# A change to a kernel

A Trainium2 kernel in raw Bass. Each change is traced through the code before it is run; then its result is given, and at the end why.

## The inputs

From the reference program:

~~~python
kernel_name = 'mk_gnn_resnorm_d4_gnn_r64_9af2a5'
~~~

The reference program's inputs, by name, type and shape:

~~~text
x: float32 [10000, 512]
src: int32 [2500]
dst: int32 [2500]
edge_attr_20: float32 [2500, 20]
edge_attr_4: float32 [2500, 4]
edge_attr_64: float32 [2500, 64]
edge_weight: float32 [2500]
L0_gnn_W1: float32 [1088, 512]
L0_gnn_b1: float32 [512]
L0_gnn_W2: float32 [512, 512]
L0_gnn_b2: float32 [512]
L0_gnn_W3: float32 [1024, 512]
L0_gnn_b3: float32 [512]
L0_gnn_W4: float32 [512, 512]
L0_gnn_b4: float32 [512]
L0_gnn_gamma: float32 [512]
L0_gnn_beta: float32 [512]
L1_gnn_W_l: float32 [512, 512]
L1_gnn_b_l: float32 [512]
L1_gnn_W_r: float32 [512, 512]
L1_gnn_gamma: float32 [512]
L1_gnn_beta: float32 [512]
L2_gnn_w_in2f_s: float32 [128, 32]
L2_gnn_w_in2f_v: float32 [128, 32]
L2_gnn_W1: float32 [20, 32]
L2_gnn_b1: float32 [32]
L2_gnn_W2: float32 [32, 192]
L2_gnn_b2: float32 [192]
L2_gnn_w_f2o1_s: float32 [64, 128]
L2_gnn_w_f2o1_v: float32 [64, 128]
L2_gnn_w_f2o2_s: float32 [128, 128]
L2_gnn_w_f2o2_v: float32 [128, 128]
L3_gnn_W: float32 [512, 1536]
~~~

## The kernel

This version passes the check below. Parts that the changes do not touch are left out, as marked.

~~~python
from contextlib import ExitStack, contextmanager
import numpy as np
import concourse.bass as bass
from concourse import mybir
F32 = mybir.dt.float32
I32 = mybir.dt.int32
ALU = mybir.AluOpType
ACT = mybir.ActivationFunctionType
AX_X = mybir.AxisListType.X
P = 128
N = 10000
D = 512
KB = D // P
E = 2500
EDGE_TILES = -(-E // P)
LAST_START = E - P
OVERLAP = (EDGE_TILES - 1) * P - LAST_START
ROWS = 10240
NODE_TILES = ROWS // P
# ... lines 20 to 23 left out
F = 32
B = 128
HEADS = 8
HD = D // HEADS
ATT = D + HEADS
LN_EPS = 1e-5
# ... lines 30 to 33 left out
def at_rows(index_column):
    return bass.IndirectOffsetOnAxis(ap=index_column, axis=0)
# ... lines 36 to 71 left out
        block = ctx.enter_context(nc.Block())
# ... lines 73 to 218 left out
        bias = sb("bias", [P, 2, KB])
        attrT = sb("attrT", [EDGE64, EDGE_TILES * P])
        x_in = sb("x_in", [P, 2, 2, D])
# ... lines 222 to 228 left out
        p_T = [ps(f"p_T{i}", [P, D]) for i in range(2)]
# ... lines 230 to 234 left out
        turned, turned_out = sem("turned"), sem("turned_out")
# ... lines 236 to 250 left out
        block = ctx.enter_context(nc.Block())
# ... lines 252 to 269 left out
            def gather(t):
                if t >= 2:
                    pool.wait_ge(turned, 2 * (t - 1))
                for s in range(2):
                    pool.indirect_dma_start(
                        x_in[:, t % 2, s, :], None, k.x[:, :],
                        at_rows(k.index[:, s, t:t + 1])).then_inc(gathered[t % 2], 16)
# ... lines 277 to 308 left out
            def turn(t):
                pe.wait_ge(gathered[t % 2], 32 * (t // 2 + 1))
                for s in range(2):
                    if 2 * t + s >= 2:
                        pe.wait_ge(turned_out, 2 * t + s - 1)
                    for c in range(KB):
                        last = pe.transpose(p_T[s][:, c * P:(c + 1) * P], x_in[:, t % 2, s, c * P:(c + 1) * P],
                                            k.ident[:, :])
                    last.then_inc(turned, 1)
# ... lines 318 to 366 left out
            def turn_out(t):
                for s in range(2):
                    g = t // GROUP
                    act.wait_ge(turned, 2 * t + s + 1)
                    if g >= 2:
                        act.wait_ge(pre, chunk[0, g - 2, GROUP - 1] + 1)
                    nc.scalar.activation(xT[:, g % 2, s, :, (t % GROUP) * P:(t % GROUP + 1) * P],
                                         p_T[s][:, :].rearrange("p (c e) -> p c e", c=KB), ACT.Copy
                                         ).then_inc(turned_out, 1)
# ... lines 376 to 434 left out
def phase(nc, prefix):
    sems = []
    with ExitStack() as ctx:
        def sem(name):
            sems.append(nc.alloc_semaphore(prefix + name))
            return sems[-1]
        yield (lambda name, shape, dt=F32: ctx.enter_context(nc.sbuf_tensor(prefix + name, shape, dt)),
               lambda name, shape: ctx.enter_context(nc.psum_tensor(prefix + name, shape, F32)), sem)
    nc.clear_and_free_semaphores(sems)
    nc.all_engine_barrier()
def row_scale(pool, k, var, mean, tmp, rstd, shift, done, base, norms=1):
    factor, add = (1.0, LN_EPS) if norms == 1 else (1.0 + LN_EPS + LN_EPS ** 2, LN_EPS ** 3)
    nc = k.nc
    pool.sem_inc(k.passed_pool, 1)
    nc.gpsimd.tensor_scalar(tmp, var, factor, add, ALU.mult, ALU.add).then_inc(done, 1)
    pool.wait_ge(done, base + 1)
    nc.gpsimd.tensor_tensor(rstd, tmp, k.minus_half[:, 0:1], ALU.pow).then_inc(done, 1)
    pool.wait_ge(done, base + 2)
    pool.sem_inc(k.passed_pool, 1)
    nc.gpsimd.tensor_scalar(shift, mean, rstd, -1.0, ALU.mult, ALU.mult).then_inc(done, 1)
def dense_phase(nc, k):
    with phase(nc, "d_") as (sb, ps, sem), ExitStack() as ctx:
        two = lambda name, shape=(P, D): [sb(f"{name}{i}", list(shape)) for i in range(2)]
        xT, x, z, h, den, rec, u, uT = (two("xT", (P, KB, P)), two("x"), two("z"), two("h"),
                                        two("den"), two("rec"), two("u"), two("uT", (P, KB, P)))
        xb, y, yn, yg, xbeta, zz, x1, x1T, p_row, p_sq = (
            two("xb"), two("y"), two("yn"), two("yg"), two("xbeta"), two("zz"), two("x1"),
            two("x1T", (P, KB, P)), two("p"), two("psq"))
        stats, mv, small = two("stats", (P, 2, 6)), two("mv", (P, 2, 2)), two("small", (P, 2, 4))
# ... lines 464 to 466 left out
        xT_in, x_in, z_in, x1_out, p_out = ([sem(f"{n}{i}") for i in range(2)]
                                            for n in ("xT_in", "x_in", "z_in", "x1_out", "p_out"))
        h_pre, h_done, exp_done, den_done, rec_done, step_done, u_done, u_turned, uT_done = (
            sem(n) for n in ("h_pre", "h_done", "exp", "den", "rec", "step", "u", "u_turned", "uT"))
        o_done, xb_done, y_done, st_done, mv_done, sc_done, yn_done, xbeta_done, yg_done, zz_done = (
            sem(n) for n in ("o", "xb", "y", "st", "mv", "sc", "yn", "xbeta", "yg", "zz"))
# ... lines 473 to 475 left out
        DEPTH, PEELED = 5, 8
        def run(eng, stages):
            def turn(i, par):
                for lag, f in stages:
                    if not isinstance(i, int) or 0 <= i - lag < NODE_TILES:
                        f(i - lag, (par - lag) % 2)
            for i in range(PEELED):
                turn(i, i % 2)
            with eng.Fori(PEELED, NODE_TILES - 2, 2) as i:
                turn(i, 0)
                turn(i + 1, 1)
            for i in range(NODE_TILES - 2, NODE_TILES + DEPTH):
                turn(i, i % 2)
        def landed(i, par):
            return 16 * (i // 2 + 1) if isinstance(i, int) else (i + (2 - par)) * 8
        def rows(table, i):
            return table[bass.ds(i * P, P), :]
        block = ctx.enter_context(nc.Block())
# ... lines 494 to 496 left out
            def load(i, b):
                if not isinstance(i, int) or i >= 2:
                    sp.wait_ge(h_pre, i - 1)
                sp.dma_start(xT[b][:, :, :], k.xT[bass.ds(i * P, P), :].rearrange("p (c n) -> p c n", c=KB)
                             ).then_inc(xT_in[b], 16)
                if not isinstance(i, int) or i >= 2:
                    sp.wait_ge(h_done, i - 1)
                sp.dma_start(z[b][:, :], rows(k.sum0, i)).then_inc(z_in[b], 16)
# ... lines 505 to 530 left out
            def first(i):
                return isinstance(i, int) and i < 2
# ... lines 533 to 562 left out
        def _(act):
# ... lines 564 to 591 left out
            def normalise_x1(i, b):
# ... lines 593 to 596 left out
                nc.scalar.activation(x1[b][:, :], zz[b][:, :], ACT.Identity, bias=small[b][:, 1, 2:3],
                                     scale=small[b][:, 1, 1:2]).then_inc(x1_done, 1)
# ... lines 599 to 608 left out
        def _(dve):
            first = lambda i: isinstance(i, int) and i < 2
# ... lines 611 to 667 left out
        def _(pool):
            first = lambda i: isinstance(i, int) and i < 2
# ... lines 670 to 703 left out
def aggregate_phase(nc, k):
    with phase(nc, "a_") as (sb, ps, sem), ExitStack() as ctx:
# ... lines 706 to 712 left out
        p_T, p_A, p_S = ([ps(f"p_{n}{i}", [P, D]) for i in range(2)] for n in "TAS")
        p_sum, p_sq = ps("p_sum", [P, D]), ps("p_sq", [P, D])
        x_in, new_in = [sem(f"x_in{i}") for i in range(4)], [sem(f"new_in{i}") for i in range(4)]
        old_in, w_in, turned, turned_out, a_done, a_out, s_done, s_out, scattered = (
# ... lines 717 to 719 left out
        block = ctx.enter_context(nc.Block())
        @block.sync
        def _(sp):
            sp.dma_start(wl[:, :, :], k.L1_Wl.rearrange("(c p) n -> p c n", p=P)).then_inc(w_in, 16)
            for out, r in ((gamma, k.L1_gamma), (beta, k.L1_beta), (bl, k.L1_bl)):
                sp.dma_start(out[:, :], r.rearrange("(a n) -> a n", a=1).to_broadcast([P, D])).then_inc(w_in, 16)
# ... lines 726 to 752 left out
        def _(pe):
            def turn(t):
                pe.wait_ge(x_in[t % 4], 16 * (t // 4 + 1))
                if t >= 2:
                    pe.wait_ge(turned_out, t - 1)
                for c in range(KB):
                    last = nc.tensor.transpose(p_T[t % 2][:, c * P:(c + 1) * P],
                                               k.src_rows_sb[:, t, c * P:(c + 1) * P], k.ident[:, :])
                last.then_inc(turned, 1)
# ... lines 762 to 769 left out
            for t in range(EDGE_TILES):
# ... lines 771 to 775 left out
                for c in range(KB):
                    last = nc.tensor.matmul(p_A[t % 2][:, :], xT[t % 2][:, c, :], wl[:, c, :],
# ... lines 778 to 784 left out
            for t in range(EDGE_TILES):
                pe.wait_ge(share_done, t + 1)
                pe.wait_ge(both_done, 2 * t + 2)
                last = t == EDGE_TILES - 1
# ... lines 789 to 792 left out
        def _(act):
            def turn_out(t):
                act.wait_ge(turned, t + 1)
                if t >= 2:
                    act.wait_ge(a_done, t - 1)
                nc.scalar.activation(xT[t % 2][:, :, :], p_T[t % 2][:, :].rearrange("p (c n) -> p c n", c=KB),
                                     ACT.Copy).then_inc(turned_out, 1)
# ... lines 800 to 817 left out
        def _(dve):
            for t in range(EDGE_TILES):
# ... lines 820 to 832 left out
                nc.vector.tensor_tensor(both[t % 2][:, :], both[t % 2][:, :], old[:, t, :], ALU.mult
# ... lines 834 to 841 left out
            step(nc.vector.tensor_scalar(mean[:, :], p_sum[:, :], 1.0 / N, None, ALU.mult))
            step(nc.vector.tensor_tensor(tmp[:, :], mean[:, :], mean[:, :], ALU.mult))
            step(nc.vector.scalar_tensor_tensor(out=var[:, :], in0=p_sq[:, :], scalar=1.0 / N, in1=tmp[:, :],
                                                op0=ALU.mult, op1=ALU.subtract))
            step(nc.vector.tensor_scalar(var[:, :], var[:, :], 0.0, LN_EPS, ALU.max, ALU.add))
            dve.wait_ge(power_done, 2)
            step(nc.vector.tensor_tensor(k.bn_scale[:, :], tmp[:, :], gamma[:, :], ALU.mult))
            step(nc.vector.tensor_tensor(mean[:, :], mean[:, :], bl[:, :], ALU.add))
# ... lines 850 to 941 stand in the diff
        ws, wv = sb("ws", [P, F]), sb("wv", [P, F])
        other = [sb(f"other{i}", [P, D]) for i in range(4)]
        a, y, featT = ([sb(f"{n}{i}", [P, D]) for i in range(2)] for n in ("a", "y", "featT"))
        stats, mv, small = ([sb(f"{n}{i}", [P, w]) for i in range(2)] for n, w in (("stats", 6), ("mv", 2), ("small", 4)))
        edge, part, tile_sum = ([sb(f"{n}{i}", [P, w]) for i in range(2)]
                                for n, w in (("edge", 8 * F), ("part", 3 * F), ("tile_sum", 8 * F)))
        p_T, p_F, p_S = ([ps(f"p_{n}{i}", [P, D]) for i in range(2)] for n in "TFS")
        w_in = sem("w_in")
        other_in = [sem(f"other_in{i}") for i in range(4)]
        scaled, shifted, leaky, y_done, st, mv_done, sc, x2_done = (
            sem(n) for n in ("scaled", "shifted", "leaky", "y", "st", "mv", "sc", "x2"))
        turned, turned_out, feat, s_part, v_part, dot, edge_done, s_done, s_out, scattered = (
            sem(n) for n in ("turned", "turned_out", "feat", "s_part", "v_part", "dot", "edge", "s_done", "s_out", "scat"))
# ... lines 955 to 960 left out
        block = ctx.enter_context(nc.Block())
        @block.sync
        def _(sp):
            sp.dma_start(ws[:, :], k.L2_ws).then_inc(w_in, 16)
            sp.dma_start(wv[:, :], k.L2_wv).then_inc(w_in, 16)
        @block.gpsimd
        def _(pool):
            def gather(u):
                if u >= 4:
                    pool.wait_ge(y_done if u - 4 < T else scaled, u - 3)
                table, side = (k.x1, 1) if u < T else (k.p, 0)
                pool.indirect_dma_start(other[u % 4][:, :], None, table[:, :],
                                        at_rows(k.index[:, side, u % T:u % T + 1])).then_inc(other_in[u % 4], 16)
            def scale(u):
                if u >= T:
                    pool.wait_ge(other_in[u % 4], 16 * (u // 4 + 1))
                if u >= 2:
                    pool.wait_ge(y_done, u - 1)
                nc.gpsimd.tensor_tensor(a[u % 2][:, :], p_of(u), k.bn_scale[:, :], ALU.mult).then_inc(scaled, 1)
            def row(u):
                b = u % 2
                pool.wait_ge(mv_done, u + 1)
                if u >= 2:
                    pool.wait_ge(x2_done, u - 1)
                row_scale(pool, k, mv[b][:, 1:2], mv[b][:, 0:1], small[b][:, 0:1], small[b][:, 1:2],
                          small[b][:, 2:3], sc, 3 * u)
# ... lines 987 to 1005 left out
        def _(dve):
            def norm(u):
# ... lines 1008 to 1052 left out
        def _(act):
            def x2_row(u):
                b = u % 2
                act.wait_ge(sc, 3 * u + 3)
                nc.scalar.activation(x2_of(u), y[b][:, :], ACT.Identity, bias=small[b][:, 2:3],
                                     scale=small[b][:, 1:2]).then_inc(x2_done, 1)
            def turn_out(t):
                act.wait_ge(turned, t + 1)
                if t >= 2:
                    act.wait_ge(feat, t - 1)
                nc.scalar.activation(featT[t % 2][:, :], p_T[t % 2][:, :], ACT.Copy).then_inc(turned_out, 1)
# ... lines 1064 to 1076 left out
        def _(pe):
            def turn(t):
                pe.wait_ge(x2_done, t + 1)
                if t >= 2:
                    pe.wait_ge(turned_out, t - 1)
                x2 = k.dst_rows_sb[:, t, :]
                vector = x2[:, B:].rearrange("p (b c) -> p c b", c=3)
                for c in range(4):
                    last = nc.tensor.transpose(p_T[t % 2][:, c * P:(c + 1) * P],
                                               x2[:, 0:B] if c == 0 else vector[:, c - 1, :], k.ident[:, :])
                last.then_inc(turned, 1)
            def features(t):
                pe.wait_ge(turned_out, t + 1)
                if t >= 2:
                    pe.wait_ge(edge_done, t - 1)
                for c in range(4):
                    last = nc.tensor.matmul(p_F[t % 2][:, c * F:(c + 1) * F], featT[t % 2][:, c * P:(c + 1) * P],
                                            (ws if c == 0 else wv)[:, :], start=True, stop=True)
                last.then_inc(feat, 1)
            def tile_sums(t):
# ... lines 1097 to 1101 left out
                nc.tensor.matmul(p_S[t % 2][:, 0:8 * F], k.same_src[:, t, :], edge[t % 2][:, :], start=True, stop=True
                                 ).then_inc(s_done, 1)
            pe.wait_ge(w_in, 32)
            for u in range(T + 3):
                if u < T:
                    turn(u)
                if 1 <= u <= T:
                    features(u - 1)
                if 0 <= u - 2 < T:
                    tile_sums(u - 2)
def equivariant_phase(nc, k):
    with phase(nc, "q_") as (sb, ps, sem), ExitStack() as ctx:
        U, BATCH = 2 * EDGE_TILES, 4
        NB = U // BATCH
        w1s, w1v, w2s, w2v = sb("w1s", [2 * F, B]), sb("w1v", [2 * F, B]), sb("w2s", [B, B]), sb("w2v", [B, B])
        sums = [sb(f"sums{i}", [P, 8 * F]) for i in range(4)]
        sumT = [sb(f"sumT{i}", [2 * F, 4, P]) for i in range(2)]
        outT = [sb(f"outT{i}", [P, BATCH, D]) for i in range(2)]
        mag, low, logs, pos = (sb(n, [P, BATCH, B]) for n in ("mag", "low", "logs", "pos"))
        y = [sb(f"y{i}", [P, D]) for i in range(2)]
        stats, mv, small = ([sb(f"{n}{i}", [P, w]) for i in range(2)] for n, w in (("stats", 6), ("mv", 2), ("small", 4)))
        p_T = [ps(f"p_T{i}", [2 * F, 4, P]) for i in range(2)]
        p_O, p_R = ([ps(f"p_{n}{i}", [P, D]) for i in range(2)] for n in "OR")
        w_in = sem("w_in")
        sums_in = [sem(f"sums_in{i}") for i in range(4)]
        turned, turned_out, first_done, first_out, act_steps, pos_done, ssp_done, second_done = (
            sem(n) for n in ("turned", "turned_out", "first", "first_out", "act", "pos", "ssp", "second"))
        y_s, y_done, st, mv_done, sc, x3_done = (sem(n) for n in ("y_s", "y", "st", "mv", "sc", "x3"))
        def rows_of(u):
            return (k.src_rows_sb, k.dst_rows_sb)[u % 2][:, u // 2, :]
        block = ctx.enter_context(nc.Block())
        @block.sync
# ... lines 1134 to 1139 stand in the diff
                if u >= 4:
                    pool.wait_ge(turned, u - 3)
                pool.indirect_dma_start(sums[u % 4][:, :], None, k.sum2[:, :],
                                        at_rows(k.index[:, u % 2, u // 2:u // 2 + 1])).then_inc(sums_in[u % 4], 16)
            def row(u):
                b = u % 2
                pool.wait_ge(mv_done, u + 1)
                if u >= 2:
# ... lines 1148 to 1174 stand in the diff
                    nc.tensor.matmul(p_O[b][:, 0:P], w1s[:, :], sumT[b][:, 0, :], start=True, stop=True)
                    nc.tensor.matmul(p_O[b][:, P:D], w1v[:, :], sumT[b][:, 1:4, :].rearrange("k c n -> k (c n)"),
                                     start=True, stop=True).then_inc(first_done, 1)
            def second(n):
                for u in range(BATCH * n, BATCH * (n + 1)):
                    b = u % 2
                    pe.wait_ge(ssp_done, n + 1)
                    if u >= 2:
                        pe.wait_ge(y_done, u - 1)
                    for c in range(4):
# ... lines 1185 to 1190 stand in the diff
                if n:
# ... lines 1192 to 1206 stand in the diff
                        nc.scalar.activation(outT[n % 2][:, u % BATCH, :], p_O[b][:, :], ACT.Copy,
                                             scale=(2 * F) ** -0.5).then_inc(first_out, 1)
                    act.wait_ge(first_out, BATCH * (n + 1))
                    if n:
                        act.wait_ge(ssp_done, n)
                    for out, in_, func, bias, scale in (
# ... lines 1213 to 1215 left out
                        nc.scalar.activation(out, in_, func, bias=bias, scale=scale).then_inc(act_steps, 1)
                        steps += 1
                        act.wait_ge(act_steps, steps)
                if n:
                    for u in range(BATCH * (n - 1), BATCH * n):
                        b = u % 2
# ... lines 1222 to 1227 stand in the diff
                if n < NB:
                    dve.wait_ge(first_out, BATCH * (n + 1))
                    nc.vector.tensor_scalar(pos[:, :, :], outT[n % 2][:, :, 0:B], 0.0, None, ALU.max
# ... lines 1231 to 1233 left out
                    nc.vector.scalar_tensor_tensor(out=outT[n % 2][:, :, 0:B], in0=logs[:, :, :], scalar=-LOG2,
                                                   in1=pos[:, :, :], op0=ALU.add, op1=ALU.add).then_inc(ssp_done, 1)
                    dve.wait_ge(ssp_done, n + 1)
                if n:
                    for u in range(BATCH * (n - 1), BATCH * n):
# ... lines 1239 to 1243 left out
                        nc.vector.scalar_tensor_tensor(out=y[b][:, 0:B], in0=p_R[b][:, 0:B], scalar=inv,
                                                       in1=x2[:, 0:B], op0=ALU.mult, op1=ALU.add).then_inc(y_s, 1)
                        nc.vector.scalar_tensor_tensor(
                            out=y[b][:, B:D].rearrange("p (d c) -> p c d", c=3),
                            in0=p_R[b][:, B:D].rearrange("p (c d) -> p c d", c=3), scalar=inv,
                            in1=x2[:, B:D].rearrange("p (d c) -> p c d", c=3), op0=ALU.mult, op1=ALU.add
                            ).then_inc(y_done, 1)
                        dve.wait_ge(y_s, u + 1)
                        dve.wait_ge(y_done, u + 1)
                        nc.vector.bn_stats(stats[b][:, :], y[b][:, :]).then_inc(st, 1)
                        dve.wait_ge(st, u + 1)
# ... lines 1255 to 1263 stand in the diff
        prod = sb("prod", [P, D])
        diag = sb("diag", [HEADS, HEADS, P])
        away = [sb(f"away{i}", [P, P]) for i in range(2)]
        cand = sb("cand", [P, HEADS, P])
        tile_max, known = ([sb(f"{n}{i}", [P, HEADS]) for i in range(2)] for n in ("tile_max", "known"))
        p_T = [ps(f"p_T{i}", [P, D]) for i in range(2)]
        p_q, p_k, p_w = ps("p_q", [P, D]), ps("p_k", [P, D]), ps("p_w", [HEADS, P])
        p_all = ps("p_all", [P, HEADS, P])
        w_in, known_in, max_gone = sem("w_in"), sem("known_in"), sem("max_gone")
        turned, turned_out, q_done, k_done, q_out, prod_done, aw_done, aw_turned, diag_done, spread = (
            sem(n) for n in ("turned", "turned_out", "q_done", "k_done", "q_out", "prod", "aw", "aw_turned", "diag", "spread"))
        away_done, cand_done, tile_max_done, merged = (sem(n) for n in ("away", "cand", "tile_max", "merged"))
        block = ctx.enter_context(nc.Block())
        @block.sync
# ... lines 1278 to 1283 stand in the diff
            def turn(t):
                for s, rows in enumerate((k.src_rows_sb, k.dst_rows_sb)):
                    if t >= 1:
                        pe.wait_ge(turned_out, 2 * t - 1 + s)
                    for c in range(KB):
                        last = nc.tensor.transpose(p_T[s][:, c * P:(c + 1) * P], rows[:, t, c * P:(c + 1) * P],
                                                   k.ident[:, :])
                    last.then_inc(turned, 1)
            def scores(t):
# ... lines 1293 to 1295 left out
                nc.tensor.transpose(p_w[:, :], k.scores[:, t, :], k.ident[:, :]).then_inc(aw_turned, 1)
            def spread_scores(t):
# ... lines 1298 to 1300 left out
                for half in range(2):
                    hs = slice(half * HEADS // 2, (half + 1) * HEADS // 2)
                    last = nc.tensor.matmul(p_all[:, hs, :], k.ones[0:HEADS, :], diag[:, hs, :], start=True, stop=True)
                last.then_inc(spread, 1)
            turn(0)
            pe.wait_ge(w_in, 32)
            for t in range(T + 1):
                if t < T:
                    pe.wait_ge(turned_out, 2 * t + 2)
                    if t:
                        pe.wait_ge(q_out, t)
                    for c in range(KB):
                        last = nc.tensor.matmul(p_q[:, :], srcT[t % 2][:, c, :], wqk[:, c, 0:D],
                                                start=(c == 0), stop=(c == KB - 1))
                    last.then_inc(q_done, 1)
                if t:
                    scores(t - 1)
                if t < T:
# ... lines 1319 to 1322 left out
                    for c in range(KB):
                        last = nc.tensor.matmul(p_k[:, :], k.dst_rows_sb[:, t, c * P:(c + 1) * P], wqk[:, c, D:2 * D],
                                                start=(c == 0), stop=(c == KB - 1))
                    last.then_inc(k_done, 1)
# ... lines 1327 to 1329 left out
        def _(act):
            def turn_out(t):
                act.wait_ge(turned, 2 * t + 1)
                if t >= 2:
                    act.wait_ge(q_done, t - 1)
                nc.scalar.activation(srcT[t % 2][:, :, :], p_T[0][:, :].rearrange("p (c n) -> p c n", c=KB), ACT.Copy
                                     ).then_inc(turned_out, 1)
                act.wait_ge(turned, 2 * t + 2)
                nc.scalar.activation(k.dst_rows_sb[:, t, :], p_T[1][:, :], ACT.Copy).then_inc(turned_out, 1)
            turn_out(0)
            for t in range(T):
# ... lines 1341 to 1343 left out
                nc.scalar.activation(away[t % 2][:, :], same, ACT.Copy, bias=-BIG, scale=BIG).then_inc(away_done, 1)
                act.wait_ge(q_done, t + 1)
                if t >= 2:
                    act.wait_ge(prod_done, t - 1)
# ... lines 1348 to 1353 stand in the diff
                dve.wait_ge(known_in, 16 * (t + 1))
                nc.vector.tensor_tensor(known[t % 2][:, :], known[t % 2][:, :], tile_max[t % 2][:, :], ALU.max
                                        ).then_inc(merged, 1)
            def tile_maximum(t):
# ... lines 1358 to 1361 left out
                nc.vector.tensor_tensor(cand[:, :, :], p_all[:, :, :],
                                        away[t % 2][:, :].rearrange("p (a e) -> p a e", a=1)
                                        .to_broadcast([P, HEADS, P]), ALU.add).then_inc(cand_done, 1)
# ... lines 1365 to 1369 left out
            for t in range(T + 1):
                if t < T:
# ... lines 1372 to 1375 left out
                    nc.vector.tensor_tensor(prod[:, :], p_k[:, :], q[t % 2][:, :], ALU.mult).then_inc(prod_done, 1)
                    dve.wait_ge(prod_done, t + 1)
                    nc.vector.tensor_reduce(k.scores[:, t, :], prod[:, :].rearrange("p (h f) -> p h f", h=HEADS), AX_X,
                                            ALU.add).then_inc(aw_done, 1)
# ... lines 1380 to 1382 left out
                if t < T:
                    dve.wait_ge(aw_turned, t + 1)
                    if t:
                        dve.wait_ge(spread, t)
                    nc.vector.tensor_tensor(
# ... lines 1388 to 1393 stand in the diff
                if t:
# ... lines 1395 to 1400 stand in the diff
            pool.wait_ge(max_gone, 16 * T)
def values_phase(nc, k):
    with phase(nc, "v_") as (sb, ps, sem), ExitStack() as ctx:
        T = EDGE_TILES
        top = sb("top", [P, T, HEADS])
# ... lines 1406 to 1416 stand in the diff
                if t >= 4:
                    pool.wait_ge(top_in[t % 4], 16 * (t // 4))
# ... lines 1419 to 1429 stand in the diff
            def tile_sums(t):
                pe.wait_ge(both_done, t + 1)
                pe.wait_ge(weights_in, t + 1)
# ... lines 1433 to 1437 left out
            for t in range(T):
                if t >= 2:
                    pe.wait_ge(both_done, t - 1)
                for c in range(KB):
                    last = nc.tensor.matmul(p_v[t % 2][:, :], k.dst_rows_sb[:, t, c * P:(c + 1) * P], k.wv[:, c, :],
                                            start=(c == 0), stop=(c == KB - 1))
                last.then_inc(v_done, 1)
# ... lines 1445 to 1448 left out
        def _(dve):
# ... lines 1450 to 1452 left out
            for t in range(T):
# ... lines 1454 to 1458 left out
                nc.vector.tensor_tensor(
                    both[t % 2][:, 0:D].rearrange("p (h f) -> p h f", h=HEADS),
# ... lines 1461 to 1466 stand in the diff
                act.wait_ge(less, t + 1)
                nc.scalar.activation(weight[:, t, :], top[:, t, :], ACT.Exp).then_inc(weighed, 1)
            for t in range(T):
                act.wait_ge(s_done, t + 1)
                if t >= 2:
# ... lines 1472 to 1477 stand in the diff
        sums = [sb(f"sums{i}", [P, ATT]) for i in range(4)]
        inv = [sb(f"inv{i}", [P, HEADS]) for i in range(2)]
        y, out = ([sb(f"{n}{i}", [P, D]) for i in range(2)] for n in ("y", "out"))
        stats, mv, small = ([sb(f"{n}{i}", [P, w]) for i in range(2)] for n, w in (("stats", 6), ("mv", 2), ("small", 4)))
        sums_in = [sem(f"sums_in{i}") for i in range(4)]
        inv_done, att, y_done, st, mv_done, sc, out_done, gone = (
            sem(n) for n in ("inv", "att", "y", "st", "mv", "sc", "out", "gone"))
        block = ctx.enter_context(nc.Block())
        @block.gpsimd
        def _(pool):
            def gather(t):
                if t >= 4:
                    pool.wait_ge(att, t - 3)
                pool.indirect_dma_start(sums[t % 4][:, :], None, k.sum3[:, :], at_rows(k.index[:, 0, t:t + 1])
                                        ).then_inc(sums_in[t % 4], 16)
            for t in range(3):
                gather(t)
            for t in range(T + 2):
                if t + 3 < T:
                    gather(t + 3)
                if t < T:
                    b = t % 2
                    pool.wait_ge(mv_done, t + 1)
                    if t >= 2:
                        pool.wait_ge(out_done, t - 1)
                    row_scale(pool, k, mv[b][:, 1:2], mv[b][:, 0:1], small[b][:, 0:1], small[b][:, 1:2],
                              small[b][:, 2:3], sc, 3 * t)
                if 0 <= t - 1 < T:
                    pool.wait_ge(out_done, t)
                    if t >= 2:
                        pool.wait_ge(gone, 16 * (t - 1))
                    pool.indirect_dma_start(k.out[:, :], at_rows(k.unique[:, 0, t - 1:t]), out[(t - 1) % 2][:, :], None
                                            ).then_inc(gone, 16)
            pool.wait_ge(gone, 16 * T)
        @block.vector
        def _(dve):
            for t in range(T):
                b = t % 2
                dve.wait_ge(sums_in[t % 4], 16 * (t // 4 + 1))
# ... lines 1517 to 1536 left out
        def _(act):
            for t in range(T):
                b = t % 2
                act.wait_ge(sc, 3 * t + 3)
                if t >= 2:
                    act.wait_ge(gone, 16 * (t - 1))
                nc.scalar.activation(out[b][:, :], y[b][:, :], ACT.Identity, bias=small[b][:, 2:3],
                                     scale=small[b][:, 1:2]).then_inc(out_done, 1)
# ... lines 1545 to 1550 left out
def build(nc, args, out, debug=None):
# ... lines 1552 to 1590 left out
    k.sum0, k.x1, k.p, k.sum2, k.sum3, k.max3 = (
        kinds.get(name) if name in kinds else nc.dram_tensor(name, [ROWS, width], F32).ap() for name, width in TABLES)
    with ExitStack() as ctx:
        ctx.enter_context(nc.allow_non_contiguous_dma(reason="bias columns and strided weights"))
        sb = lambda name, shape, dt=F32: ctx.enter_context(nc.sbuf_tensor(name, shape, dt))
        sem = lambda name: ctx.enter_context(nc.semaphore(name))
        k.ident, k.ones, k.minus_half = sb("ident", [P, P]), sb("ones", [P, P]), sb("minus_half", [P, 4])
        k.index, k.unique = sb("index", [P, 2, EDGE_TILES], I32), sb("unique", [P, 2, EDGE_TILES], I32)
# ... lines 1599 to 1601 left out
        k.filters = sb("filters", [P, EDGE_TILES, 8, F])
        k.filters_done, k.dense_weights_in, k.acc_zero, k.half_set, k.passed_dve, k.passed_pool = sem("filters_done"), sem("dense_weights_in"), sem("acc_zero"), sem("half_set"), sem("passed_dve"), sem("passed_pool")
        setup_phase(nc, k)
        k.column_acc = sb("column_acc", [P, 2, D])
        with ExitStack() as dense:
            sbd = lambda name, shape: dense.enter_context(nc.sbuf_tensor(name, shape, F32))
# ... lines 1608 to 1610 left out
            dense_phase(nc, k)
        k.bn_scale, k.bn_shift = sb("bn_scale", [P, D]), sb("bn_shift", [P, D])
# ... lines 1613 to 1620 stand in the diff
        values_phase(nc, k)
        attended_rows_phase(nc, k)
def kernel(**inputs):
# ... lines 1624 to 1630 left out
    arrays = {
        "x": x,
        "xT": np.ascontiguousarray(x.reshape(NODE_TILES, P, KB, P).transpose(0, 3, 2, 1)).reshape(ROWS, D),
# ... lines 1634 to 1651 left out
~~~

## The check

Each version is built for the chip and then run in the instruction-level simulator with its race detector on. The run must end, and the outputs must be finite and agree with the reference within bounds. A version can fail by a data race, a semaphore race, a deadlock, NaN or inf, wrong values, a read of memory that it has not written, or a refusal by the build. The simulator fills memory that was never written with NaN and refuses most reads of bytes that still belong to an earlier tile. The race detector takes semaphore waits and drains, with what follows from them, as order. Queue order serves between TensorE's matmuls and transposes, except in the row-tile case below; on another engine it does not order a compute instruction's write after an earlier compute instruction's read, whatever the distance. It also counts as data races, when nothing orders them, two engines on one PSUM bank and 32-partition quadrant, reads included; two matmuls from different row tiles of one tiling mode into one bank and quadrant; and two Pool instructions in which different Q7 cores both read or both write the same 16 partitions, the cores being counted from each operand's start partition. A wait on an engine's compute instruction covers its earlier compute instructions. Most reads of SBUF or PSUM bytes last written under another tensor's name are refused, padding included.

## Change 1, to the kernel above

~~~diff
--- before.py
+++ after.py
@@ -850,92 +850,55 @@
             step(nc.vector.tensor_tensor(mean[:, :], bl[:, :], mean[:, :], ALU.subtract))
             step(nc.vector.tensor_tensor(mean[:, :], mean[:, :], k.bn_scale[:, :], ALU.mult))
             step(nc.vector.tensor_tensor(k.bn_shift[:, :], mean[:, :], beta[:, :], ALU.add))
-def final_rows_phase(nc, k):
-    with phase(nc, "f_") as (sb, ps, sem), ExitStack() as ctx:
-        two = lambda name, shape=(P, D): [sb(f"{name}{i}", list(shape)) for i in range(2)]
-        p, x1, a, y, out = two("p"), two("x1"), two("a"), two("y"), two("out")
-        stats, mv, small = two("stats", (P, 6)), two("mv", (P, 2)), two("small", (P, 4))
-        p_in, x_in, out_gone = ([sem(f"{n}{i}") for i in range(2)] for n in ("p_in", "x_in", "out_gone"))
-        scaled, shifted, leaky, y_done, st, mv_done, sc, out_done = (
-            sem(n) for n in ("scaled", "shifted", "leaky", "y", "st", "mv", "sc", "out"))
-        DEPTH = 2
-        def run(eng, stages):
-            def turn(i, par):
-                for lag, f in stages:
-                    if not isinstance(i, int) or 0 <= i - lag < NODE_TILES:
-                        f(i - lag, (par - lag) % 2)
-            for i in range(DEPTH + 2):
-                turn(i, i % 2)
-            with eng.Fori(DEPTH + 2, NODE_TILES - 1, 2) as i:
-                turn(i, 0)
-                turn(i + 1, 1)
-            for i in range(NODE_TILES, NODE_TILES + DEPTH):
-                turn(i, i % 2)
-        def landed(i, par):
-            return 16 * (i // 2 + 1) if isinstance(i, int) else (i + (2 - par)) * 8
-        first = lambda i: isinstance(i, int) and i < 2
-        rows = lambda table, i: table[bass.ds(i * P, P), :]
-        block = ctx.enter_context(nc.Block())
-        @block.sync
-        def _(sp):
-            def load(i, b):
-                if not first(i):
-                    sp.wait_ge(scaled, i - 1)
-                sp.dma_start(p[b][:, :], rows(k.p, i)).then_inc(p_in[b], 16)
-                if not first(i):
-                    sp.wait_ge(y_done, i - 1)
-                sp.dma_start(x1[b][:, :], rows(k.x1, i)).then_inc(x_in[b], 16)
-            def store(i, b):
-                sp.wait_ge(out_done, i + 1)
-                sp.dma_start(rows(k.out, i), out[b][:, :]).then_inc(out_gone[b], 16)
-            run(sp, [(0, load), (2, store)])
-            for b in range(2):
-                sp.wait_ge(out_gone[b], 16 * (NODE_TILES // 2))
-        @block.gpsimd
-        def _(pool):
-            def scale(i, b):
-                pool.wait_ge(p_in[b], landed(i, b))
-                if not first(i):
-                    pool.wait_ge(leaky, i - 1)
-                nc.gpsimd.tensor_tensor(a[b][:, :], p[b][:, :], k.bn_scale[:, :], ALU.mult).then_inc(scaled, 1)
-                pool.wait_ge(scaled, i + 1)
-                nc.gpsimd.tensor_tensor(a[b][:, :], a[b][:, :], k.bn_shift[:, :], ALU.add).then_inc(shifted, 1)
-            def row(i, b):
-                pool.wait_ge(mv_done, i + 1)
-                if not first(i):
-                    pool.wait_ge(out_done, i - 1)
-                row_scale(pool, k, mv[b][:, 1:2], mv[b][:, 0:1], small[b][:, 0:1], small[b][:, 1:2],
-                          small[b][:, 2:3], sc, 3 * i, norms=3)
-            run(pool, [(0, scale), (1, row)])
-        @block.vector
-        def _(dve):
-            def norm(i, b):
-                dve.wait_ge(shifted, i + 1)
-                nc.vector.scalar_tensor_tensor(out=a[b][:, :], in0=a[b][:, :], scalar=0.01, in1=a[b][:, :],
-                                               op0=ALU.mult, op1=ALU.max).then_inc(leaky, 1)
-                dve.wait_ge(leaky, i + 1)
-                dve.wait_ge(x_in[b], landed(i, b))
-                if not first(i):
-                    dve.wait_ge(out_done, i - 1)
-                nc.vector.scalar_tensor_tensor(out=y[b][:, :], in0=x1[b][:, :], scalar=2.0, in1=a[b][:, :],
-                                               op0=ALU.mult, op1=ALU.add).then_inc(y_done, 1)
-                dve.wait_ge(y_done, i + 1)
-                nc.vector.bn_stats(stats[b][:, :], y[b][:, :]).then_inc(st, 1)
-                dve.wait_ge(st, i + 1)
-                if not first(i):
-                    dve.wait_ge(sc, 3 * i - 3)
-                dve.sem_inc(k.passed_dve, 1)
-                nc.vector.bn_aggr(mv[b][:, :], stats[b][:, :]).then_inc(mv_done, 1)
-            run(dve, [(0, norm)])
-        @block.scalar
-        def _(act):
-            def out_row(i, b):
-                act.wait_ge(sc, 3 * i + 3)
-                if not first(i):
-                    act.wait_ge(out_gone[b], landed(i - 2, b))
-                nc.scalar.activation(out[b][:, :], y[b][:, :], ACT.Identity, bias=small[b][:, 2:3],
-                                     scale=small[b][:, 1:2]).then_inc(out_done, 1)
-            run(act, [(1, out_row)])
+def plain_load(nc, k, sp, i):
+    b = i % 2
+    if i >= 2:
+        sp.wait_ge(k.plain_y, i - 1)
+    sp.dma_start(k.plain_p_rows[b][:, :], k.p[i * P:(i + 1) * P, :]).then_inc(k.plain_p_in[b], 16)
+    sp.dma_start(k.plain_x1_rows[b][:, :], k.x1[i * P:(i + 1) * P, :]).then_inc(k.plain_x1_in[b], 16)
+def plain_store(nc, k, sp, i):
+    b = i % 2
+    sp.wait_ge(k.plain_out, i + 1)
+    sp.dma_start(k.out[i * P:(i + 1) * P, :], k.plain_y_rows[b][:, :]).then_inc(k.plain_gone[b], 16)
+def plain_scale(nc, k, pool, i):
+    b = i % 2
+    pool.wait_ge(k.plain_p_in[b], 16 * (i // 2 + 1))
+    nc.gpsimd.tensor_tensor(k.plain_p_rows[b][:, :], k.plain_p_rows[b][:, :], k.bn_scale[:, :], ALU.mult
+                            ).then_inc(k.plain_scaled, 1)
+def plain_norm(nc, k, dve, i):
+    b = i % 2
+    a, y = k.plain_p_rows[b], k.plain_y_rows[b]
+    dve.wait_ge(k.plain_scaled, i + 1)
+    nc.vector.tensor_tensor(a[:, :], a[:, :], k.bn_shift[:, :], ALU.add).then_inc(k.plain_shifted, 1)
+    dve.wait_ge(k.plain_shifted, i + 1)
+    nc.vector.scalar_tensor_tensor(out=a[:, :], in0=a[:, :], scalar=0.01, in1=a[:, :], op0=ALU.mult, op1=ALU.max
+                                   ).then_inc(k.plain_leaky, 1)
+    dve.wait_ge(k.plain_leaky, i + 1)
+    dve.wait_ge(k.plain_x1_in[b], 16 * (i // 2 + 1))
+    if i >= 2:
+        dve.wait_ge(k.plain_gone[b], 16 * (i // 2))
+    nc.vector.scalar_tensor_tensor(out=y[:, :], in0=k.plain_x1_rows[b][:, :], scalar=2.0, in1=a[:, :],
+                                   op0=ALU.mult, op1=ALU.add).then_inc(k.plain_y, 1)
+    dve.wait_ge(k.plain_y, i + 1)
+    nc.vector.bn_stats(k.plain_stats[b][:, :], y[:, :]).then_inc(k.plain_st, 1)
+    dve.wait_ge(k.plain_st, i + 1)
+    if i >= 2:
+        dve.wait_ge(k.plain_sc, 3 * i - 3)
+    nc.vector.bn_aggr(k.plain_mv[b][:, :], k.plain_stats[b][:, :]).then_inc(k.plain_mv_done, 1)
+def plain_row_scale(nc, k, pool, i):
+    b = i % 2
+    mv, small = k.plain_mv[b], k.plain_small[b]
+    pool.wait_ge(k.plain_mv_done, i + 1)
+    if i >= 2:
+        pool.wait_ge(k.plain_out, i - 1)
+    row_scale(pool, k, mv[:, 1:2], mv[:, 0:1], small[:, 0:1], small[:, 1:2], small[:, 2:3], k.plain_sc, 3 * i,
+              norms=3)
+def plain_row(nc, k, act, i):
+    b = i % 2
+    y, small = k.plain_y_rows[b], k.plain_small[b]
+    act.wait_ge(k.plain_sc, 3 * i + 3)
+    nc.scalar.activation(y[:, :], y[:, :], ACT.Identity, bias=small[:, 2:3], scale=small[:, 1:2]
+                         ).then_inc(k.plain_out, 1)
 def edge_rows_phase(nc, k):
     with phase(nc, "e_") as (sb, ps, sem), ExitStack() as ctx:
         T = EDGE_TILES
@@ -1134,6 +1097,10 @@
         def _(sp):
             for out, w in ((w1s, k.L2_o1s), (w1v, k.L2_o1v), (w2s, k.L2_o2s), (w2v, k.L2_o2v)):
                 sp.dma_start(out[:, :], w).then_inc(w_in, 16)
+            for u in range(U):
+                plain_load(nc, k, sp, u)
+                if u >= 2:
+                    plain_store(nc, k, sp, u - 2)
         @block.gpsimd
         def _(pool):
             def gather(u):
@@ -1148,27 +1115,34 @@
                     pool.wait_ge(x3_done, u - 1)
                 row_scale(pool, k, mv[b][:, 1:2], mv[b][:, 0:1], small[b][:, 0:1], small[b][:, 1:2],
                           small[b][:, 2:3], sc, 3 * u)
+            for u in range(BATCH):
+                gather(u)
             for n in range(NB + 1):
                 for u in range(BATCH * n, BATCH * (n + 1)):
-                    if n == 0:
-                        gather(u)
+                    if u < U:
+                        plain_scale(nc, k, pool, u)
                     if n >= 1:
                         row(u - BATCH)
-                    if n >= 0 and u + BATCH < U:
+                    if u + BATCH < U:
                         gather(u + BATCH)
+                    if 1 <= u <= U:
+                        plain_row_scale(nc, k, pool, u - 1)
         @block.tensor
         def _(pe):
             pe.wait_ge(w_in, 64)
+            def turn(u):
+                pe.wait_ge(sums_in[u % 4], 16 * (u // 4 + 1))
+                if u >= 2:
+                    pe.wait_ge(turned_out, u - 1)
+                for c in range(4):
+                    last = nc.tensor.transpose(p_T[u % 2][:, c, :], sums[u % 4][:, c * 2 * F:(c + 1) * 2 * F],
+                                               k.ident[:, :])
+                last.then_inc(turned, 1)
             def first(n):
                 for u in range(BATCH * n, BATCH * (n + 1)):
                     b = u % 2
-                    pe.wait_ge(sums_in[u % 4], 16 * (u // 4 + 1))
-                    if u >= 2:
-                        pe.wait_ge(turned_out, u - 1)
-                    for c in range(4):
-                        last = nc.tensor.transpose(p_T[b][:, c, :], sums[u % 4][:, c * 2 * F:(c + 1) * 2 * F],
-                                                   k.ident[:, :])
-                    last.then_inc(turned, 1)
+                    if u + 1 < U:
+                        turn(u + 1)
                     pe.wait_ge(turned_out, u + 1)
                     if u >= 2:
                         pe.wait_ge(first_out, u - 1)
@@ -1185,6 +1159,7 @@
                         last = nc.tensor.matmul(p_R[b][:, c * P:(c + 1) * P], outT[n % 2][:, u % BATCH, c * P:(c + 1) * P],
                                                 (w2s if c == 0 else w2v)[:, :], start=True, stop=True)
                     last.then_inc(second_done, 1)
+            turn(0)
             for n in range(NB + 1):
                 if n < NB:
                     first(n)
@@ -1192,15 +1167,19 @@
                     second(n - 1)
         @block.scalar
         def _(act):
+            def turn_out(u):
+                act.wait_ge(turned, u + 1)
+                if u >= 2:
+                    act.wait_ge(first_done, u - 1)
+                nc.scalar.activation(sumT[u % 2][:, :, :], p_T[u % 2][:, :, :], ACT.Copy).then_inc(turned_out, 1)
             steps = 0
+            turn_out(0)
             for n in range(NB + 1):
                 if n < NB:
                     for u in range(BATCH * n, BATCH * (n + 1)):
                         b = u % 2
-                        act.wait_ge(turned, u + 1)
-                        if u >= 2:
-                            act.wait_ge(first_done, u - 1)
-                        nc.scalar.activation(sumT[b][:, :, :], p_T[b][:, :, :], ACT.Copy).then_inc(turned_out, 1)
+                        if u + 1 < U:
+                            turn_out(u + 1)
                         act.wait_ge(first_done, u + 1)
                         if n >= 2:
                             act.wait_ge(second_done, BATCH * (n - 1))
@@ -1222,6 +1201,11 @@
                         act.wait_ge(sc, 3 * u + 3)
                         nc.scalar.activation(rows_of(u), y[b][:, :], ACT.Identity, bias=small[b][:, 2:3],
                                              scale=small[b][:, 1:2]).then_inc(x3_done, 1)
+                        if u + BATCH <= U:
+                            plain_row(nc, k, act, u + BATCH - 1)
+                else:
+                    for u in range(1, BATCH):
+                        plain_row(nc, k, act, u - 1)
         @block.vector
         def _(dve):
             for n in range(NB + 1):
@@ -1255,9 +1239,15 @@
                         if u >= 2:
                             dve.wait_ge(sc, 3 * u - 3)
                         nc.vector.bn_aggr(mv[b][:, :], stats[b][:, :]).then_inc(mv_done, 1)
+                        if u + BATCH < U:
+                            plain_norm(nc, k, dve, u + BATCH)
+                else:
+                    for u in range(BATCH):
+                        plain_norm(nc, k, dve, u)
 def scores_phase(nc, k):
     with phase(nc, "s_") as (sb, ps, sem), ExitStack() as ctx:
         T = EDGE_TILES
+        PLAIN = 2 * T
         wqk = sb("wqk", [P, KB, 2 * D])
         srcT = [sb(f"srcT{i}", [P, KB, P]) for i in range(2)]
         q = [sb(f"q{i}", [P, D]) for i in range(2)]
@@ -1278,6 +1268,9 @@
         def _(sp):
             sp.dma_start(wqk[:, :, :], k.L3_W[:, 0:2 * D].rearrange("(c p) n -> p c n", p=P)).then_inc(w_in, 16)
             sp.dma_start(k.wv[:, :, :], k.L3_W[:, 2 * D:3 * D].rearrange("(c p) n -> p c n", p=P)).then_inc(w_in, 16)
+            for i in range(PLAIN, PLAIN + T):
+                plain_load(nc, k, sp, i)
+                plain_store(nc, k, sp, i - 2)
             sp.wait_ge(w_in, 32)
         @block.tensor
         def _(pe):
@@ -1348,6 +1341,7 @@
                 nc.scalar.activation(q[t % 2][:, :], p_q[:, :], ACT.Copy, scale=float(HD) ** -0.5).then_inc(q_out, 1)
                 if t + 1 < T:
                     turn_out(t + 1)
+                plain_row(nc, k, act, PLAIN + t - 1)
         @block.vector
         def _(dve):
             def merge(t):
@@ -1388,6 +1382,7 @@
                         diag[:, :, :], p_w[:, :].rearrange("h (a e) -> h a e", a=1).to_broadcast([HEADS, HEADS, P]),
                         k.ident[0:HEADS, 0:HEADS].rearrange("h (g a) -> h g a", a=1).to_broadcast([HEADS, HEADS, P]),
                         ALU.mult).then_inc(diag_done, 1)
+                    plain_norm(nc, k, dve, PLAIN + t)
         @block.gpsimd
         def _(pool):
             for t in range(T):
@@ -1395,6 +1390,9 @@
                     pool.wait_ge(max_gone, 16 * t)
                 pool.indirect_dma_start(known[t % 2][:, :], None, k.max3[:, :], at_rows(k.index[:, 0, t:t + 1])
                                         ).then_inc(known_in, 16)
+                plain_scale(nc, k, pool, PLAIN + t)
+                if t:
+                    plain_row_scale(nc, k, pool, PLAIN + t - 1)
                 pool.wait_ge(merged, t + 1)
                 pool.indirect_dma_start(k.max3[:, :], at_rows(k.unique[:, 0, t:t + 1]), known[t % 2][:, :], None
                                         ).then_inc(max_gone, 16)
@@ -1406,11 +1404,21 @@
         weight = sb("weight", [P, T, HEADS])
         both = [sb(f"both{i}", [P, ATT]) for i in range(2)]
         tile_sum = [sb(f"tile_sum{i}", [P, ATT]) for i in range(2)]
+        PLAIN = 3 * T
         p_v, p_S, p_W = ([ps(f"p_{n}{i}", [P, D]) for i in range(2)] for n in "vSW")
         top_in = [sem(f"top_in{i}") for i in range(4)]
         v_done, less, weighed, weights_in, both_done, s_done, s_out, scattered = (
             sem(n) for n in ("done", "less", "weighed", "weights_in", "both", "s_done", "s_out", "scattered"))
         block = ctx.enter_context(nc.Block())
+        @block.sync
+        def _(sp):
+            for i in range(PLAIN, PLAIN + T):
+                plain_load(nc, k, sp, i)
+                plain_store(nc, k, sp, i - 2)
+            for i in range(PLAIN + T - 2, PLAIN + T):
+                plain_store(nc, k, sp, i)
+            for b in range(2):
+                sp.wait_ge(k.plain_gone[b], 16 * (NODE_TILES // 2))
         @block.gpsimd
         def _(pool):
             for t in range(T):
@@ -1419,11 +1427,14 @@
                 pool.indirect_dma_start(top[:, t, :], None, k.max3[:, :], at_rows(k.index[:, 0, t:t + 1])
                                         ).then_inc(top_in[t % 4], 16)
             for t in range(T):
+                plain_scale(nc, k, pool, PLAIN + t)
+                plain_row_scale(nc, k, pool, PLAIN + t - 1)
                 pool.wait_ge(s_out, 2 * t + 2)
                 if t:
                     pool.wait_ge(scattered, 16 * t)
                 pool.indirect_dma_start(k.sum3[:, :], at_rows(k.unique[:, 0, t:t + 1]), tile_sum[t % 2][:, :], None,
                                         compute_op=ALU.add).then_inc(scattered, 16)
+            plain_row_scale(nc, k, pool, PLAIN + T - 1)
             pool.wait_ge(scattered, 16 * T)
         @block.tensor
         def _(pe):
@@ -1461,6 +1472,7 @@
                     p_v[t % 2][:, :].rearrange("p (h f) -> p h f", h=HEADS),
                     weight[:, t, :].rearrange("p (h a) -> p h a", a=1).to_broadcast([P, HEADS, HD]), ALU.mult
                     ).then_inc(both_done, 1)
+                plain_norm(nc, k, dve, PLAIN + t)
         @block.scalar
         def _(act):
             for t in range(T):
@@ -1472,6 +1484,8 @@
                     act.wait_ge(scattered, 16 * (t - 1))
                 nc.scalar.activation(tile_sum[t % 2][:, 0:D], p_S[t % 2][:, :], ACT.Copy).then_inc(s_out, 1)
                 nc.scalar.activation(tile_sum[t % 2][:, D:ATT], p_W[t % 2][:, 0:HEADS], ACT.Copy).then_inc(s_out, 1)
+                plain_row(nc, k, act, PLAIN + t - 1)
+            plain_row(nc, k, act, PLAIN + T - 1)
 def attended_rows_phase(nc, k):
     with phase(nc, "o_") as (sb, ps, sem), ExitStack() as ctx:
         T = EDGE_TILES
@@ -1613,8 +1627,15 @@
         k.src_rows_sb, k.dst_rows_sb = sb("src_rows_sb", [P, EDGE_TILES, D]), sb("dst_rows_sb", [P, EDGE_TILES, D])
         k.scores = sb("scores", [P, EDGE_TILES, HEADS])
         aggregate_phase(nc, k)
-        final_rows_phase(nc, k)
         edge_rows_phase(nc, k)
+        k.plain_p_rows, k.plain_x1_rows, k.plain_y_rows = (
+            [sb(f"plain_{n}{i}", [P, D]) for i in range(2)] for n in ("p", "x1", "y"))
+        k.plain_stats, k.plain_mv, k.plain_small = (
+            [sb(f"plain_{n}{i}", [P, w]) for i in range(2)] for n, w in (("stats", 6), ("mv", 2), ("small", 4)))
+        k.plain_p_in, k.plain_x1_in, k.plain_gone = (
+            [sem(f"plain_{n}{i}") for i in range(2)] for n in ("p_in", "x1_in", "gone"))
+        k.plain_scaled, k.plain_shifted, k.plain_leaky, k.plain_y, k.plain_st, k.plain_mv_done, k.plain_sc, k.plain_out = (
+            sem("plain_" + n) for n in ("scaled", "shifted", "leaky", "y_done", "st", "mv_done", "sc", "out"))
         equivariant_phase(nc, k)
         k.wv = sb("wv", [P, KB, D])
         scores_phase(nc, k)
~~~

### Trace

1. The hunks, in order.
- `final_rows_phase` is removed, and with it the loops over 80 tiles and their semaphores. The new helpers `plain_load/store/scale/norm/row_scale/row` use `k.plain_*` buffers in two slots each.
- Equivariant sync: loads 0..39 and stores 0..37.
- Equivariant Pool: gathers 0..3 are hoisted, and `plain_scale` and `plain_row_scale` are interleaved.
- Equivariant PE: the transposes become `turn(u)`, issued one tile ahead (`turn(u + 1)` inside `first`). They touch `sums_in`, `turned_out`, `turned` and `p_T`.
- Equivariant Act: `turn_out(u + 1)` goes one ahead, and `plain_row` is added.
- Equivariant DVE: `plain_norm` is added.
- Scores: plain tiles 40..59 on all queues but PE.
- Values: plain tiles 60..79, a new sync block, and the final waits on `plain_gone`.
- `build`: the phase call is removed, and six [128,512] buffers, small buffers and semaphores are added.

2. Constants: E = 2500 gives EDGE_TILES = 20, so U = 40, BATCH = 4, NB = 10 and NODE_TILES = 80.
Tile coverage in the equivariant phase:
- Pool scales u = 0..39 and row-scales 0..39 (`1 <= u <= U`, u up to 43).
- DVE norms 0..3 at n = 0, then u+4 for u = 0..35, which is 4..39.
- Act rows 0, 1, 2 at n = 0, then u+3 for u = 0..36, which is 3..39.

Scores and values continue with 40..59 and 60..79. The last stores are 78 and 79, and each `plain_gone` slot reaches 16*40 = 640, the awaited value. Counts close.

3. Plain buffer reuse, middle trip i = 4, slot 0.
- The load waits `plain_y >= 3`, so tile 2's `p` and `x1` reads are done.
- `plain_norm(4)` writes `y` after `plain_gone[0] >= 32`, which is store 2 landed. Store 2 follows `plain_out` 3, so Act's in-place row is finished.
- `bn_stats(4)` overwrites the stats that `bn_aggr(2)` read. Is that ordered on DVE? `plain_gone` 32 follows `plain_out` 3, then `plain_sc` 9, then `plain_mv_done` 3, so yes, through semaphores.
- `bn_aggr(4)` waits `plain_sc >= 9`, so Pool has read mv of tile 2.
- `plain_row_scale(4)` waits `plain_out >= 3` before rewriting small.

No race here.

4. DMA semaphores: can two loads share `plain_p_in[0]` in flight? Load 2 waits `plain_y >= 1`, which follows `plain_scaled` 1, which follows the full 16 of load 0. The x1 side is held by `plain_x1_in[b]` before y. This matches the Trainium skill's DMA page, which advises one semaphore per in-flight slot. Closed.

5. Early-trip liveness, n = 0.
- Pool issues gathers 0..3. Then u = 0 runs `plain_scale(0)` and `gather(4)` (waits `turned >= 1`).
- u = 1 runs `plain_scale(1)`, `gather(5)` and `plain_row_scale(0)`.
- The last waits for DVE's `plain_norm(0)`, after the n = 0 ssp, which needs `first_out >= 4`.
- PE's `first(0)` at u = 3 calls `turn(4)`, which waits `sums_in[0] >= 32`, that is gathers 0 and 4. Gather 4 was issued at Pool's u = 0, before any blocking row scale. It arrives.
- Act's `turn_out(4)` gets `turned` 5, then `first_done` 4, then `first_out` 4.
- DVE then runs norms 0 and 1, Pool row-scales 0, Act does `plain_row(0)`, sync stores 0, and norm 2 sees `plain_gone[0] >= 16`.
- Pool's `plain_row_scale(2)` at u = 3 waits `plain_out >= 1`, which is met. Gathers 6 and 7 wait `turned` 3 and 4, both met.

n = 0 drains.

6. Is the one-ahead turn fed at n = 1? PE runs `first(1)` for u = 4..7 and only afterwards `second(0)`. In it, `if u + 1 < U: turn(u + 1)` calls `turn(5)`, `turn(6)`, `turn(7)` and, at u = 7, `turn(8)`. The last waits `pe.wait_ge(sums_in[u % 4], 16 * (u // 4 + 1))`, that is `sums_in[0] >= 48`, so gather 8 must have been issued.

7. Where is gather 8? Pool at n = 1, u = 4 runs in this order: `plain_scale(4)`; `if n >= 1: row(u - BATCH)`, that is `row(0)`; then `gather(u + BATCH)`, that is `gather(8)`. `plain_scale(4)` needs load 4, which needs `plain_y` 3, met by norm 2. `row(0)` opens with `pool.wait_ge(mv_done, u + 1)`, that is `mv_done >= 1`. Pool issues gather 8 only after that wait.

8. Who raises `mv_done` to 1? The only printed increment in this phase is `nc.vector.bn_aggr(mv[b]...).then_inc(mv_done, 1)`, in DVE's `if n:` loop, first at n = 1 for u = 0. Before that loop, DVE at n = 1 executes `dve.wait_ge(first_out, BATCH * (n + 1))`, that is `first_out >= 8`.

9. Who raises `first_out` to 8? Act at n = 1, u = 7 first runs `turn_out(8)`, which waits `turned >= 9`, and then `first_done >= 8`. Only PE's `turn(8)` brings `turned` to 9. PE's own matmuls for u = 7 also stand behind `turn(8)`.

The cycle is closed by printed lines alone: PE `turn(8)` waits gather 8; gather 8 sits behind Pool `row(0)`, which waits `mv_done` 1; that sits behind DVE's wait for `first_out` 8; that sits behind Act's `turn_out(8)`, which waits PE's `turn(8)`.

10. Could another increment break it? `sums_in[0]` gets 16 from each of gathers 0, 4, 8, and so on, so it stays at 32. The 16s of other slots go to other semaphores. The name `mv_done` is created by this phase's `sem`, and the plain work uses the distinct `k.plain_mv_done`. In the former order `first(1)` consumed only gathers 4..7, all issued at n = 0, so `second(0)` was reachable. Looking one tile ahead crosses the batch boundary, while Pool still supplies gather 8 behind `row(0)`.

11. Faults that could come before the stall.
- `p_T[u % 2]`: `turn(u)` waits `turned_out >= u - 1`, which covers Act's read of u-2. Each [64,4,128] fp32 tensor is one 2 KiB bank, so PE and Act sit on different banks.
- `sumT[u % 2]`: `turn_out(u)` waits `first_done >= u - 1`, which covers the matmuls of u-2.
- `sums`: gather u waits `turned >= u - 3`.

Pool operands are all SBUF, and so legal as to memory space: the Trainium skill's PSUM page bars GpSimd from PSUM. The added rows cost about 12 KiB per partition; the full space total cannot be formed from the printed lines. Nothing earlier is seen.

12. Weighing: the plain pipeline's counts and reuse close, while the look-ahead turn creates a four-engine cycle at tile 8 on every schedule. The forecast is a hang in the equivariant phase, with PE at `sums_in[0] >= 48`, Pool at `mv_done >= 1`, Act at `turned >= 9` and DVE at `first_out >= 8`.

Verdict before the run: it deadlocks (chance of passing: 2 in 100).

### Result

The version deadlocked.

~~~text
DeadlockException: Deadlock detected!
simulate(): machine quiescent with 6 timeline(s) still parked — deadlock:
  Core 0: PL waits for DVE, DVE waits for ACT, ACT waits for PE, PE waits for PL.
  The program has branches, so an instruction said to be still to come may never run.
  Core 0: PL is stuck at I-7770 (EventSemaphore, just before kernel.py:449): q_mv (Sem136) is 0 and must be >= 1. DVE I-9835 (BNStatsAggregate, kernel.py:1241) would add 1, but comes 8 instructions after I-9823, where DVE is stuck; 39 more instructions would add to it.
  Core 0: DVE is stuck at I-9823 (TensorScalarPtr, kernel.py:1214): q_first_out (Sem128) is 7 and must be >= 8. ACT I-9350 (Activation, kernel.py:1186) would add 1, but comes 2 instructions after I-9347, where ACT is stuck; 32 more instructions would add to it.
  Core 0: ACT is stuck at I-9347 (EventSemaphore, just before kernel.py:1174): q_turned (Sem125) is 8 and must be >= 9. PE I-8738 (Matmult, kernel.py:1138) would add 1, but comes 4 instructions after I-8734, where PE is stuck; 31 more instructions would add to it.
  Core 0: PE is stuck at I-8734 (EventSemaphore, just before kernel.py:1138): q_sums_in0 (Sem121) is 32 and must be >= 48. PL I-7780 (DMACopy, kernel.py:1109) would add 16, but comes 6 instructions after I-7770, where PL is stuck; 7 more instructions would add to it.
  Core 0: SP is stuck at I-7533 (DMACopy, kernel.py:862): plain_out (Sem119) is 3 and must be >= 4. ACT I-9362 (Activation, kernel.py:900) would add 1, but comes 11 instructions after I-9347, where ACT is stuck; 77 more instructions would add to it.
~~~

## Trying a fix

Steps 6 to 9 found this: `q_sums_in0` 32 of 48 is gather 8, behind Pool's `q_mv` wait in `row(0)`. Issuing `gather(u + BATCH)` first keeps the look-ahead. Also, `plain_out` totals 3 + 1 + 77 = 81 increments for 80 tiles: Act repeats row 39 in scores, which needs `if t:`.

~~~diff
--- before.py
+++ after.py
@@ -1122,8 +1122,8 @@
                     if u < U:
                         plain_scale(nc, k, pool, u)
+                    if u + BATCH < U:
+                        gather(u + BATCH)
                     if n >= 1:
                         row(u - BATCH)
-                    if u + BATCH < U:
-                        gather(u + BATCH)
                     if 1 <= u <= U:
                         plain_row_scale(nc, k, pool, u - 1)
@@ -1342,5 +1342,6 @@
                 if t + 1 < T:
                     turn_out(t + 1)
-                plain_row(nc, k, act, PLAIN + t - 1)
+                if t:
+                    plain_row(nc, k, act, PLAIN + t - 1)
         @block.vector
         def _(dve):
~~~

Gather 8 waits only `turned >= 5`, which `turn(4)` in `first(0)` supplies, so `turn(8)` is fed before `row(0)` blocks; gather 12 likewise needs `turn(8)`. No buffer guard changes. With the guard, Act covers 0..39, 40..58 and 59..79 once each, 80 increments. The remaining risk is the SBUF total and the left-out waits of the scores and values phases, which look compatible but are not printed. Chance of passing: 85 in 100.

The patched version passed the check.

The run confirms that both hunks together pass; it was not run on a chip. Neither hunk was tested alone, so the pass does not prove that the `if t:` guard is needed; the code does. The patch cures the ring and keeps the look-ahead, the four `sums` slots and the plain work. It gives up only that `row(u - BATCH)` could start before the `turned` wait of `gather(u + BATCH)`.

## Why change 1 failed

A producer has to issue a tile before any wait that depends on the consumer having passed it. Before the change the batch boundary protected these lines: `first(1)` used only gathers 4..7, issued at n = 0. With the swap, `gather(u + BATCH)` waits only for `turn(u)`. For the first tile of a batch, `first` of the batch before supplies it (for tile 0, `turn(0)` before the loop). For the other tiles the same batch supplies it, from gathers already issued.

The second rule is that a stage that works in place, or whose semaphore counts tiles, runs once per tile. The repeated `plain_row` waits only a `plain_sc` value already reached. It rewrites the slot that store 39 reads, and that store may already be released. Its extra increment of `plain_out` also releases each later wait on that count one row early.

The ring lies in the program's own waits, so a chip would hang too; the Trainium skill's page on debugging hangs names unsatisfiable semaphore waits as a cause.

The trace in hindsight. The forecast of the trace was right, with the true cause. Steps 6 to 9 decided it.

Step 2 is false where it says "Scores and values continue with 40..59 and 60..79" of every queue, and where it says "Counts close." Step 1 is wrong in the same way in "plain tiles 40..59 on all queues but PE": in scores sync stores 38..57 and Pool row-scales 40..58. For Act, `plain_row(nc, k, act, PLAIN + t - 1)` runs rows 39..58 in scores and 59..79 in values, while row 39 had already run in the equivariant phase. It is normalised twice in place, and `plain_out` ends at 81. Step 12 repeats this with "the plain pipeline's counts and reuse close".

That second fault comes after the hang, so no run showed it by itself. The patched version removes it with `if t:` before the call, as Pool already had for `plain_row_scale` in the scores phase.

To carry over. When a consumer is moved ahead, check that the producer issues each tile before any wait that can be met only after the consumer has passed that tile. When a pipeline is split over phases, recount the first and last tile of each queue separately at every boundary.
